# Chunked state-space sequence mixer with gating, feed-forward and residual output

A Trainium2 kernel in raw Bass, and a series of changes to it. Each change is traced through the code, then its result is given.

The kernel works through the sequence 512 tokens per iteration, and each engine runs its own `loop` of a `main` part, which on the compute engines goes over 8 head groups, and a `tail` that stores one iteration's results and prepares the next. The PE projects, transposes and contracts into eight PSUM banks, the Scalar engine evaluates Exp, Ln and the other functions, the Vector engine does the arithmetic on banks and SBUF, GpSimd masks, combines and fades the state, and the sync engine moves `xn` and `res`. After the set-up, every dependency is a semaphore made by `count`, which declares a fixed number of events per iteration. The sync engine first adds one iteration's worth of events to each, so that `at(it, k)` names event k of iteration `it` and everything of iteration 0 counts as done. Buffers and banks are reused within an iteration, so a wait often guards a later write against an earlier read.

## The inputs

The reference program's inputs, by name, type and shape:

~~~text
L0_attn_u: float32 [4, 4096, 512]
L0_attn_W_in: float32 [2288, 512]
L0_attn_dt_bias: float32 [32]
L0_attn_B_bias: float32 [32, 64]
L0_attn_C_bias: float32 [32, 64]
L0_attn_Bn_w: float32 [64]
L0_attn_Cn_w: float32 [64]
L0_attn_D: float32 [32]
L0_attn_W_out: float32 [512, 1024]
L0_ffn_Win: float32 [512, 64]
L0_ffn_bin_: float32 [64]
L0_ffn_W1: float32 [64, 16]
L0_ffn_b1: float32 [64, 16]
L0_ffn_W2: float32 [64, 16]
L0_ffn_b2: float32 [64]
L0_ffn_Wout: float32 [64, 512]
L0_ffn_bout: float32 [512]
~~~

## The kernel

This version passes the check below. Parts that the changes do not touch are left out, as marked.

~~~python
from contextlib import ExitStack
import numpy as np
import concourse.bass as bass
from concourse import mybir
F32, F32R, F16, I32 = mybir.dt.float32, mybir.dt.float32r, mybir.dt.float16, mybir.dt.int32
ALU = mybir.AluOpType
ACT = mybir.ActivationFunctionType
AX_X = mybir.AxisListType.X
RMAX = bass.bass_isa.ReduceOp.max
P = 128
NB, T = 4, 128
TOK = NB * T
DM, KD = 512, 4
NH, HD, DS = 32, 32, 64
DI = NH * HD
HG = 4
NG = NH // HG
ROPE = 16
MID, INNER = 64, 16
NF = DS + 2 * ROPE + 1
WCOLS = 2 * DI + 3 * P
C_DTA, C_BC, C_FFN = 2 * DI, 2 * DI + P, 2 * DI + 2 * P
A_FLOOR, EPS = 1e-4, 1e-5
XN_SCALE, W_SCALE = 256.0, 4096.0
MAGIC = 1.5 * 2.0**23
TWO_PI_HI, TWO_PI_LO = 6.28125, 2 * np.pi - 6.28125
SIN_MAX = 3.1415925
A_LEAST = 1e-18
PC = {}
# ... lines 30 to 33 left out
N_PCOLS = sum(n for _, n in PC.values())
CC = {}
# ... lines 36 to 38 left out
N_CONST = sum(n for _, n in CC.values())
# ... lines 40 to 65 left out
    def __init__(self, sem, events, unit=1):
        self.sem, self.events, self.unit = sem, events, unit
    def at(self, it, k):
        return it * (self.events * self.unit) + k * self.unit
def mixer(nc, u, w_in, w_out, w_ffn, pcols, bout, mh_bias, consts, scanmask, out, n_iter):
    with ExitStack() as ctx:
        def sb(name, shape, dt=F32):
            return ctx.enter_context(nc.sbuf_tensor(name, shape, dt))
        def sem(name):
            return ctx.enter_context(nc.semaphore(name))
        counts = []
        def count(name, events, unit=1):
            c = Count(sem(name), events, unit)
            counts.append(c)
            return c
# ... lines 81 to 135 left out
        banks = [ctx.enter_context(nc.psum_tensor(f"bank{i}", [P, TOK], F32)) for i in range(8)]
# ... lines 137 to 139 left out
        def col(name, i=0, rows=slice(0, P)):
            a, _ = PC[name]
            return pc[rows, a + i:a + i + 1]
        def const(name, rows=slice(0, P)):
            a, n = CC[name]
            return cst[rows, a:a + n]
# ... lines 146 to 159 left out
        dt_ok, decay_rate, ea_ok, a_ok, lna_ok = count("dt_ok", 2), count("decay_rate", 1), count("ea_ok", 1), count("a_ok", 2), count("lna_ok", 1)
        cum_ok, cum_hi, cum_lo = count("cum_ok", 1), count("cum_hi", 2), count("cum_lo", 2)
        wd_ok, we_ok, gdt_ok, hm_ok, hm_mm, gw_ok = count("wd_ok", 1), count("we_ok", 1), count("gdt_ok", 1), count("hm_ok", 1), count("hm_mm", 1), count("gw_ok", 1)
        dend_ok, dend_mm, dec_ok = count("dend_ok", NB), count("dend_mm", 1), count("dec_ok", 1)
        sq_ok, ms_mm, ms_ln, rms_ok, bcn_ok = count("sq_ok", 1), count("ms_mm", 1), count("ms_ln", 1), count("rms_ok", 1), count("bcn_ok", 1)
        cos_mm, sin_mm, cos_ok, sinx_ok = count("cos_mm", 1), count("sin_mm", 1), count("cos_ok", 1), count("sinx_ok", 1)
        dup_mm, share, top_ok, ft_mm, ft_ok = count("dup_mm", 4), count("share", 6), count("top_ok", 1), count("ft_mm", 1), count("ft_ok", 1)
        s_ok, relu_ok, acc_ok = count("s_ok", 2), count("relu_ok", INNER), count("acc_ok", INNER)
        x_mm, z_mm, xt_ok, tr_mm, xs_ok = count("x_mm", NG), count("z_mm", NG), count("xt_ok", NG), count("tr_mm", NG), count("xs_ok", 2 * NG)
        ez_ok, sig_ok, gate_ok = count("ez_ok", NG), count("sig_ok", 2 * NG), count("gate_ok", NG)
        h1_ok, h2_ok = count("h1_ok", 4 * NG), count("h2_ok", 4 * NG)
        diff_mm, cb_mm, exp_ok, mask_ok, s_mul = count("diff_mm", 2 * NG), count("cb_mm", 2 * NG), count("exp_ok", 2 * NG), count("mask_ok", 2 * NG), count("s_mul", 2 * NG)
        pool_step, dve_step, sp_step = sem("pool_step"), sem("dve_step"), sem("sp_step")
        y_mm, t1_ok, yc_ok = count("y_mm", 2 * NG), count("t1_ok", 2 * NG), count("yc_ok", 2 * NG)
        e_mm, e_ok = count("e_mm", NG), count("e_ok", NG)
        dx_ok, ysum_ok, y_ok = count("dx_ok", NG), count("ysum_ok", NG), count("y_ok", NG)
        f_mm, fs_ok, h_mm, faded, state_ok = count("f_mm", NG), count("fs_ok", NG), count("h_mm", NG), count("faded", NG), count("state_ok", 2 * NG)
        out_mm, res_ok, out_ok = count("out_mm", NB), count("res_ok", NB), count("out_ok", NB)
        res_in = [count(f"res_in{i}", 2, 16) for i in range(2)]
        stored = [count(f"stored{i}", 2, 16) for i in range(2)]
        def wait(eng, c, it, k):
            eng.wait_ge(c.sem, c.at(it, k))
        def loop(eng, main, tail):
            tail(0, False, True)
            if n_iter > 1:
                with eng.Fori(1, n_iter) as it:
                    main(it, True)
                    tail(it, True, True)
            main(n_iter, False)
            tail(n_iter, True, False)
# ... lines 190 to 199 left out
        def _(sp):
            for c in counts:
                sp.sem_inc(c.sem, c.events * c.unit)
            for i, k in enumerate(stage_blocks[:2]):
                sp.dma_start(stage[i], w_in_k[k]).then_inc(stage_in[i % 2], 16)
            sp.dma_start(cst[:, :], consts).then_inc(loaded, 16)
            sp.dma_start(pc[:, :], pcols).then_inc(loaded, 16)
            sp.dma_start(scan_keep[:, :], scanmask).then_inc(loaded, 16)
            sp.dma_start(bout_bc[:, :], bout.broadcast_to([P, DM])).then_inc(loaded, 16)
            sp.dma_start(mh[DS:DS + ROPE, :, :], mh_bias[0:1].broadcast_to([ROPE, NH, DS])).then_inc(loaded, 16)
            sp.dma_start(mh[DS + ROPE:NF, :, :], mh_bias[1:2].broadcast_to([ROPE + 1, NH, DS])).then_inc(loaded, 16)
            sp.dma_start(mh[0:DS, :, :], mh_bias[1:2].broadcast_to([DS, NH, DS])).then_inc(loaded, 16)
            sp.dma_start(wo[:, :, :], w_out.rearrange("(k p) n -> p k n", p=P)).then_inc(loaded, 16)
            sp.dma_start(wf[:, :], w_ffn).then_inc(loaded, 16)
            for i, k in enumerate(stage_blocks):
                if 2 <= i < 4:
                    sp.wait_ge(absmax_done, i - 1)
                    sp.dma_start(stage[i % 2], w_in_k[k]).then_inc(stage_in[i % 2], 16)
                if i >= 4:
                    sp.wait_ge(lo_done, i - 3)
                    sp.dma_start(stage[i % 2], w_in_k[k]).then_inc(stage_in[i % 2], 16)
            def sp_wait(c, it, k):
                wait(sp, c, it, k)
                sp.sem_inc(sp_step, 1)
            def load_u(n):
                sp_wait(normed, n - 1, NB)
                sp_wait(xt_mm, n - 1, KD)
                sp_wait(gdt_ok, n - 1, 1)
                sp_wait(a_ok, n - 1, 2)
                sp_wait(sin_ok, n - 1, 1)
                sp.dma_start(xn[:, :, :], u_chunk[n - 1]).then_inc(u_in.sem, 16)
            def main(it, pre):
                if pre:
                    load_u(it + 1)
                for b in range(2):
                    sp_wait(stored[b], it, 0)
                    sp.dma_start(res[:, b, :], u_chunk[it - 1, :, b, :]).then_inc(res_in[b].sem, 16)
            def tail(it, outs, pre):
                if not outs:
                    load_u(1)
                    return
                for b in range(NB):
                    sp_wait(out_ok, it, b + 1)
                    sp.dma_start(out_chunk[it - 1, :, b, :], res[:, b % 2, :]).then_inc(stored[b % 2].sem, 16)
                    if b < 2:
                        sp_wait(stored[b], it, 1)
                        sp.dma_start(res[:, b, :], u_chunk[it - 1, :, b + 2, :]).then_inc(res_in[b].sem, 16)
            loop(sp, main, tail)
            for b in range(2):
                sp_wait(stored[b], n_iter, 2)
        @block.gpsimd
        def _(pool):
            pool.wait_ge(absmax_done, KD)
            pool.wait_ge(scale_done, 1)
            nc.gpsimd.partition_all_reduce(scales[:, 9:10], scales[:, 8:9], P, RMAX).then_inc(allmax_done, 1)
            pool.wait_ge(lo_done, KD)
            nc.gpsimd.memset(state[:, :, :, :], 0.0).then_inc(st_zero, 1)
            def mask(it, n):
                wait(pool, exp_ok, it, n)
                pool.sem_inc(pool_step, 1)
                v = decay[:, (n - 1) % 2].rearrange("p j b q t -> p (j b q) t")
                nc.gpsimd.affine_select(out=v, in_=v, compare_op=ALU.is_ge, fill=0.0, base=0,
                                        pattern=[[0, 8], [1, T]], channel_multiplier=-1).then_inc(mask_ok.sem, 1)
            def finish(it, g):
                wait(pool, xt_ok, it, g + 1)
                wait(pool, y_ok, it, g)
                pool.sem_inc(pool_step, 1)
                nc.gpsimd.tensor_scalar(dx[:, :], x_t[:, g % 2, :], col("D", g), None, ALU.mult).then_inc(dx_ok.sem, 1)
                wait(pool, dx_ok, it, g + 1)
                wait(pool, yc_ok, it, 2 * g + 2)
                nc.gpsimd.tensor_tensor(dx[:, :], dx[:, :], yc[:, :], ALU.add).then_inc(ysum_ok.sem, 1)
                wait(pool, ysum_ok, it, g + 1)
                wait(pool, gate_ok, it, g + 1)
                wait(pool, out_mm, it, 0)
                nc.gpsimd.tensor_tensor(y[:, g, :], dx[:, :], gate[:, g % 2, :], ALU.mult).then_inc(y_ok.sem, 1)
            def main(it, pre):
                for g in range(NG):
                    mask(it, 2 * g + 1)
                    if g:
                        finish(it, g - 1)
                    mask(it, 2 * g + 2)
                    wait(pool, y_mm, it, 2 * g + 2)
                    wait(pool, dec_ok, it, 1)
                    wait(pool, state_ok, it, 2 * (g + 1) - 2 * NG)
                    s = state[:, g * HG:(g + 1) * HG]
                    d = dec[:, :, g * HG:(g + 1) * HG].rearrange("p b h -> p h b").unsqueeze(3).broadcast_to([P, HG, NB, HD])
                    nc.gpsimd.tensor_tensor(s, s, d, ALU.mult).then_inc(faded.sem, 1)
                finish(it, NG - 1)
            def tail(it, outs, pre):
                if not outs:
                    pool.wait_ge(st_zero, 1)
                    return
                for b in range(NB):
                    wait(pool, res_in[b % 2], it, b // 2 + 1)
                    nc.gpsimd.tensor_tensor(res[:, b % 2, :], res[:, b % 2, :], bout_bc[:, :], ALU.add).then_inc(res_ok.sem, 1)
            pool.wait_ge(loaded, 16 * n_loads)
            loop(pool, main, tail)
        @block.scalar
        def _(act):
# ... lines 299 to 303 left out
            def norm(n):
                wait(act, bn2, n, NB)
                nc.scalar.activation(nt[:, 0, :], mv[:, :, 1], ACT.Ln, bias=col("eps")).then_inc(var_ln.sem, 1)
                wait(act, var_ln, n, 1)
                wait(act, normed, n - 1, NB)
                nc.scalar.activation(nt[:, 1, :], nt[:, 0, :], ACT.Exp, scale=-0.5).then_inc(rstd0.sem, 1)
            def exp_diff(it, n):
                wait(act, diff_mm, it, n)
                wait(act, y_mm, it, n - 2)
                v = decay[:, (n - 1) % 2]
                for j in range(2):
                    e = nc.scalar.activation(v[:, j], dbank[j][:, :].rearrange("p (b q t) -> p b q t", b=2, q=2), ACT.Exp)
                e.then_inc(exp_ok.sem, 1)
            def x_out(it, g):
                wait(act, x_mm, it, g + 1)
                wait(act, dx_ok, it, g - 1)
                wait(act, tr_mm, it, g - 1)
                nc.scalar.activation(x_t[:, g % 2, :], gp0[:, :], ACT.Copy, scale=ds_col).then_inc(xt_ok.sem, 1)
            def z_exp(it, g):
                wait(act, z_mm, it, g + 1)
                wait(act, gate_ok, it, g)
                nc.scalar.activation(sig[:, :], gp1[:, :], ACT.Exp, scale=nds_col).then_inc(ez_ok.sem, 1)
            def e_out(it, g):
                wait(act, e_mm, it, g + 1)
                wait(act, yc_ok, it, 2 * g - 2)
                nc.scalar.activation(ecum[:, g % 2, :], cA[:, :], ACT.Exp).then_inc(e_ok.sem, 1)
            def hidden(it, j):
                wait(act, s_ok, it, 2)
                wait(act, acc_ok, it, j - 1)
                nc.scalar.activation(relu[:, j % 2, :], s_mid[:, :], ACT.Relu, bias=col("b1", j),
                                     scale=col("W1", j)).then_inc(relu_ok.sem, 1)
            def main(it, pre):
                for g in range(NG):
                    exp_diff(it, 2 * g + 1)
                    if g + 1 < NG:
                        x_out(it, g + 1)
                    exp_diff(it, 2 * g + 2)
                    hidden(it, 2 * g)
                    hidden(it, 2 * g + 1)
                    if g + 1 < NG:
                        z_exp(it, g + 1)
                    if g == NG - 2 and pre:
                        norm(it + 1)
                    wait(act, f_mm, it, g + 1)
                    wait(act, h_mm, it, g)
                    nc.scalar.activation(fs[:, :, :], gp0[0:NF, :].rearrange("p (b c) -> p b c", b=NB),
                                         ACT.Copy).then_inc(fs_ok.sem, 1)
                    if g + 1 < NG:
                        e_out(it, g + 1)
            def tail(it, outs, pre):
# ... lines 354 to 359 left out
                for k in range(KD):
                    wait(act, xt_mm, n, k + 1)
                    nc.scalar.activation(x_hi[:, k, :], xt_bank[k][:, :], ACT.Copy).then_inc(hi_ok.sem, 1)
                wait(act, dta_mm, n, 1)
                wait(act, xt_mm, n, KD)
                nc.scalar.activation(xb, gp0[0:64, :], ACT.Identity, bias=col("dtbias", 0, slice(0, 64)),
                                     scale=scales[0:64, 0:1]).then_inc(xb_ok.sem, 1)
                wait(act, xb_ok, n, 1)
                nc.scalar.activation(lg, xb, ACT.Abs).then_inc(soft.sem, 1)
                wait(act, soft, n, 1)
                nc.scalar.activation(lg, lg, ACT.Exp, scale=-1.0).then_inc(soft.sem, 1)
                wait(act, soft, n, 2)
                nc.scalar.activation(lg, lg, ACT.Ln, bias=1.0).then_inc(soft.sem, 1)
# ... lines 373 to 375 left out
                wait(act, dup_mm, n - 1, 4)
                nc.scalar.activation(rms_a[:, :], gp1[:, :], ACT.Square, scale=ds_col).then_inc(sq_ok.sem, 1)
                wait(act, ffn_mm, n, 1)
                wait(act, relu_ok, it, INNER)
                for h in range(2):
                    r = slice(MID * h, MID * h + MID)
                    nc.scalar.activation(s_mid[r, :], dA[r, h * 256:h * 256 + 256], ACT.Identity,
                                         bias=col("bin", 0, r), scale=scales[r, 0:1]).then_inc(s_ok.sem, 1)
                wait(act, angle, n, 7)
                wait(act, ft_mm, n - 1, 1)
                wait(act, sin_mm, n - 1, 1)
                nc.scalar.activation(feat[DS:DS + 2 * ROPE, :], th, ACT.Sin).then_inc(sin_ok.sem, 1)
                nc.scalar.preload_act_table_set("natural_log_exp_and_others")
                wait(act, decay_rate, n, 1)
                nc.scalar.activation(av, av, ACT.Exp, scale=-1.0).then_inc(ea_ok.sem, 1)
                wait(act, a_ok, n, 2)
                nc.scalar.activation(av, av, ACT.Ln).then_inc(lna_ok.sem, 1)
                wait(act, cum_ok, n, 1)
                wait(act, diff_mm, it, 2 * NG)
                wait(act, e_mm, it, NG)
                wait(act, dend_ok, it, NB)
                nc.scalar.activation(cum_r[0:NH, :], cum, ACT.Copy).then_inc(cum_hi.sem, 1)
                nc.scalar.activation(ncum_r[0:NH, :], cum, ACT.Copy, scale=-1.0).then_inc(cum_hi.sem, 1)
                wait(act, wd_ok, n, 1)
                nc.scalar.activation(wd, wd, ACT.Exp).then_inc(we_ok.sem, 1)
                wait(act, ms_mm, n, 1)
                wait(act, gate_ok, it, NG)
                nc.scalar.activation(rms_b[:, :], dB[:, :], ACT.Ln, bias=col("eps")).then_inc(ms_ln.sem, 1)
                wait(act, ms_ln, n, 1)
                nc.scalar.activation(rms_b[:, :], rms_b[:, :], ACT.Exp, scale=-0.5).then_inc(rms_ok.sem, 1)
                wait(act, cos_mm, n, 1)
                wait(act, h2_ok, it, 4 * NG)
                nc.scalar.activation(cosx[:, :], gp0[:, :], ACT.Identity, bias=col("onerow")).then_inc(cos_ok.sem, 1)
                wait(act, sin_mm, n, 1)
                nc.scalar.activation(sinx[:, :], gp1[:, :], ACT.Copy).then_inc(sinx_ok.sem, 1)
                wait(act, hm_mm, n, 1)
                wait(act, xs_ok, it, 2 * NG)
                nc.scalar.activation(gw[:, :, :], gp0[:, 0:NB * 2 * NH].rearrange("p (b h) -> p b h", b=NB),
# ... lines 414 to 416 left out
                nc.scalar.activation(dec[:, :, :], gp1[:, 0:NB * NH].rearrange("p (b h) -> p b h", b=NB),
                                     ACT.Exp).then_inc(dec_ok.sem, 1)
                wait(act, share, n, 3)
                nc.scalar.activation(feat[0:DS, :], bshare[0:DS, :], ACT.Copy).then_inc(top_ok.sem, 1)
                wait(act, ft_mm, n, 1)
                wait(act, f_mm, it, NG)
                nc.scalar.activation(feat_t[:, :, :], dB[:, 0:NB * NF].rearrange("p (b f) -> p b f", b=NB),
                                     ACT.Copy).then_inc(ft_ok.sem, 1)
                x_out(n, 0)
                wait(act, share, n, 6)
                z_exp(n, 0)
                e_out(n, 0)
            loop(act, main, tail)
        @block.vector
        def _(dve):
            dve.wait_ge(loaded, 16 * n_loads)
            nc.vector.tensor_tensor(mh[:, :, :], mh[:, :, :], const("mmask", slice(0, NF)).unsqueeze(1).broadcast_to([NF, NH, DS]),
                                    ALU.mult).then_inc(mh_done, 1)
            dve.wait_ge(mh_done, 1)
            nc.vector.tensor_tensor(mh[:, :, :], mh[:, :, :], const("mone", slice(0, NF)).unsqueeze(1).broadcast_to([NF, NH, DS]),
                                    ALU.add).then_inc(mh_done, 1)
            nc.vector.tensor_copy(ind_r[:, :], const("ind", slice(0, 64))).then_inc(ind_ready, 1)
            nc.vector.tensor_copy(ind_ch[:, :, :], const("ind", slice(0, 64)).unsqueeze(2).broadcast_to([64, NH, HD])).then_inc(ind_ready, 1)
            nc.vector.tensor_scalar(ones_r[:, :], const("ident", slice(0, 64)), 0.0, 1.0, ALU.mult, ALU.add).then_inc(ind_ready, 1)
            nc.vector.memset(feat[96:128, :], 1.0).then_inc(ind_ready, 1)
            for i in range(KD):
                dve.wait_ge(stage_in[i % 2], 16 * (i // 2 + 1))
                nc.vector.tensor_reduce(scales[:, 4 + i:5 + i], stage[i % 2], AX_X, ALU.max,
                                        apply_absolute_value=True).then_inc(absmax_done, 1)
            dve.wait_ge(absmax_done, KD)
            nc.vector.tensor_reduce(scales[:, 8:9], scales[:, 4:8], AX_X, ALU.max).then_inc(scale_done, 1)
            dve.wait_ge(allmax_done, 1)
# ... lines 449 to 451 left out
            nc.vector.tensor_scalar(scales[:, 11:12].bitcast(I32), scales[:, 10:11].bitcast(I32), -1.0, float(254 << 23),
                                    ALU.mult, ALU.add).then_inc(scale_done, 1)
            undo = 1.0 / (XN_SCALE * W_SCALE)
            nc.vector.tensor_scalar(ds_col, scales[:, 10:11], undo, None, ALU.mult).then_inc(scale_done, 1)
            nc.vector.tensor_scalar(nds_col, scales[:, 10:11], -undo, None, ALU.mult).then_inc(scale_done, 1)
            nc.vector.tensor_scalar(wds_col, scales[:, 10:11], undo, col("normw"), ALU.mult, ALU.mult).then_inc(scale_done, 1)
            dve.wait_ge(scale_done, 6)
            for i, (k, s) in enumerate(split_blocks):
                dve.wait_ge(stage_in[s], 16 * (i // 2 + 2))
                nc.vector.tensor_scalar(stage[s], stage[s], scales[:, 11:12], W_SCALE, ALU.mult, ALU.mult).then_inc(stage_scaled, 1)
                dve.wait_ge(hi_done, i + 1)
                nc.vector.tensor_tensor(w_lo[:, k, :], stage[s], w_hi[:, k, :], ALU.subtract).then_inc(lo_done, 1)
            def norm(n):
                wait(dve, u_in, n, 1)
                for b in range(NB):
                    nc.vector.bn_stats(stats[:, b, :], xn[:, b, :]).then_inc(bn1.sem, 1)
                for b in range(NB):
                    wait(dve, bn1, n, b + 1)
                    dve.sem_inc(dve_step, 1)
                    nc.vector.bn_aggr(mv[:, b, :], stats[:, b, :]).then_inc(bn2.sem, 1)
                wait(dve, rstd0, n, 1)
                nc.vector.tensor_tensor(nt[:, 2, :], nt[:, 1, :], nt[:, 1, :], ALU.mult).then_inc(newton.sem, 1)
                wait(dve, newton, n, 1)
                nc.vector.scalar_tensor_tensor(out=nt[:, 3, :], in0=mv[:, :, 1], scalar=col("eps"), in1=nt[:, 2, :],
                                               op0=ALU.add, op1=ALU.mult).then_inc(newton.sem, 1)
                wait(dve, newton, n, 2)
                nc.vector.tensor_scalar(nt[:, 4, :], nt[:, 3, :], -0.5 * XN_SCALE, 1.5 * XN_SCALE, ALU.mult, ALU.add).then_inc(newton.sem, 1)
                wait(dve, newton, n, 3)
                nc.vector.tensor_tensor(nt[:, 0, :], nt[:, 4, :], nt[:, 1, :], ALU.mult).then_inc(newton.sem, 1)
                wait(dve, newton, n, 4)
                for b in range(NB):
                    nc.vector.tensor_scalar(xn[:, b, :], xn[:, b, :], mv[:, b, 0:1], nt[:, 0, b:b + 1],
                                            ALU.subtract, ALU.mult).then_inc(normed.sem, 1)
            def heads(it, g, q):
                slot, pair = g % 2, 2 * g + q
                if q == 0:
                    wait(dve, y_mm, it, 2 * g - 2)
                for which, (dst, base, ca, cb) in enumerate(((bh, bshare, "cA_B", "cB_B"), (ch, cshare, "cA_C", "cB_C"))):
                    k = 4 * g + 2 * q + which + 1
                    nc.vector.scalar_tensor_tensor(out=dst[:, slot, q, :], in0=cosx[:, :], scalar=col(ca, pair),
                                                   in1=base[:, :], op0=ALU.mult, op1=ALU.add).then_inc(h1_ok.sem, 1)
                    wait(dve, h1_ok, it, k)
                    nc.vector.scalar_tensor_tensor(out=dst[:, slot, q, :], in0=sinx[:, :], scalar=col(cb, pair),
                                                   in1=dst[:, slot, q, :], op0=ALU.mult, op1=ALU.add).then_inc(h2_ok.sem, 1)
            def scale_x(it, g):
                wait(dve, tr_mm, it, g + 1)
                wait(dve, f_mm, it, g - 1)
                wait(dve, gw_ok, it, 1)
                src = gp0[:, :].rearrange("p (b h d) -> p b h d", b=NB, h=HG)
                for i in range(2):
                    w = gw[:, :, i * NH + g * HG:i * NH + (g + 1) * HG].unsqueeze(3).broadcast_to([P, NB, HG, HD])
                    nc.vector.tensor_tensor(xs[:, g % 2, i].rearrange("p b (h d) -> p b h d", h=HG), src, w,
                                            ALU.mult).then_inc(xs_ok.sem, 1)
            def silu(it, g):
                wait(dve, ez_ok, it, g + 1)
                nc.vector.tensor_scalar(sig[:, :], sig[:, :], 1.0, None, ALU.add).then_inc(sig_ok.sem, 1)
                wait(dve, sig_ok, it, 2 * g + 1)
                nc.vector.reciprocal(sig[:, :], sig[:, :]).then_inc(sig_ok.sem, 1)
                wait(dve, sig_ok, it, 2 * g + 2)
                wait(dve, y_ok, it, g - 1)
                nc.vector.scalar_tensor_tensor(out=gate[:, g % 2, :], in0=gp1[:, :], scalar=ds_col, in1=sig[:, :],
                                               op0=ALU.mult, op1=ALU.mult).then_inc(gate_ok.sem, 1)
            def scores(it, n):
                wait(dve, cb_mm, it, n)
                wait(dve, mask_ok, it, n)
                for j in range(2):
                    v = decay[:, (n - 1) % 2, j].rearrange("p b q t -> p (b q t)")
                    m = nc.vector.tensor_tensor(v, cbank[j][:, :], v, ALU.mult)
                m.then_inc(s_mul.sem, 1)
            def combine(it, g, i):
                n = 2 * g + i + 1
                half = slice(i * 256, i * 256 + 256)
                wait(dve, y_mm, it, n)
                wait(dve, e_ok, it, g + 1)
                if i == 0:
                    wait(dve, ysum_ok, it, g)
                nc.vector.tensor_tensor(yc[:, half], ybank[i][:, 256:512], ecum[:, g % 2, half], ALU.mult).then_inc(t1_ok.sem, 1)
                wait(dve, t1_ok, it, n)
                nc.vector.tensor_tensor(yc[:, half], ybank[i][:, 0:256], yc[:, half], ALU.add).then_inc(yc_ok.sem, 1)
            def update_state(it, g):
                wait(dve, h_mm, it, g + 1)
                wait(dve, faded, it, g + 1)
                for j in range(2):
                    r = slice(DS * j, DS * j + DS)
                    s = state[r, g * HG + j:(g + 1) * HG:2].rearrange("p q b d -> p q (b d)")
                    nc.vector.tensor_tensor(s, gp1[r, 0:256].rearrange("p (q c) -> p q c", q=2), s,
                                            ALU.add).then_inc(state_ok.sem, 1)
            def hidden(it, j):
                wait(dve, relu_ok, it, j + 1)
                if j == 0:
                    wait(dve, out_mm, it, 0)
                    nc.vector.tensor_scalar(acc[:, :], relu[:, 0, :], col("W2", 0), col("b2"), ALU.mult, ALU.add).then_inc(acc_ok.sem, 1)
                else:
                    wait(dve, acc_ok, it, j)
                    nc.vector.scalar_tensor_tensor(out=acc[:, :], in0=relu[:, j % 2, :], scalar=col("W2", j), in1=acc[:, :],
                                                   op0=ALU.mult, op1=ALU.add).then_inc(acc_ok.sem, 1)
            def main(it, pre):
                for g in range(NG):
                    scores(it, 2 * g + 1)
                    if g:
                        update_state(it, g - 1)
                    if g + 1 < NG:
                        heads(it, g + 1, 0)
                    scores(it, 2 * g + 2)
                    combine(it, g, 0)
                    if g + 1 < NG:
                        scale_x(it, g + 1)
                        heads(it, g + 1, 1)
                        silu(it, g + 1)
                    hidden(it, 2 * g)
                    hidden(it, 2 * g + 1)
                    if g == NG - 2 and pre:
                        norm(it + 1)
                    combine(it, g, 1)
            def out_sum(it, b):
                wait(dve, out_mm, it, b + 1)
                wait(dve, res_ok, it, b + 1)
                nc.vector.tensor_tensor(res[:, b % 2, :], ybank[b % 2][:, :], res[:, b % 2, :], ALU.add).then_inc(out_ok.sem, 1)
            def tail(it, outs, pre):
# ... lines 571 to 620 left out
                wait(dve, lna_ok, n, 1)
                nc.vector.tensor_tensor_scan(cum, scan_keep[:, :], av, 0.0, ALU.mult, ALU.add).then_inc(cum_ok.sem, 1)
                wait(dve, cum_hi, n, 2)
                nc.vector.tensor_tensor(cum_r[NH:64, :], cum, cum_r[0:NH, :].bitcast(F32), ALU.subtract).then_inc(cum_lo.sem, 1)
# ... lines 625 to 630 left out
                for b in range(NB):
                    nc.vector.tensor_scalar(dend_r[:, b, :], ind_r[:, :].bitcast(F32),
                                            cum_r[:, (b + 1) * T - 1:(b + 1) * T].bitcast(F32), None, ALU.mult).then_inc(dend_ok.sem, 1)
                wait(dve, we_ok, n, 1)
                wait(dve, gdt_ok, n, 1)
                nc.vector.tensor_tensor(hm[NH:64, :], wd, hm[0:NH, :], ALU.mult).then_inc(hm_ok.sem, 1)
                if outs:
                    out_sum(it, 0)
                wait(dve, rms_ok, n, 1)
                nc.vector.scalar_tensor_tensor(out=rms_a[:, :], in0=gp1[:, :], scalar=wds_col, in1=rms_b[:, :],
                                               op0=ALU.mult, op1=ALU.mult).then_inc(bcn_ok.sem, 1)
                if outs:
                    out_sum(it, 1)
                for k, (straight, swapped, dst) in enumerate(((dB, cA, bshare), (cB, dA, cshare))):
                    wait(dve, sinx_ok, n, 1)
                    wait(dve, cos_ok, n, 1)
                    wait(dve, dup_mm, n, 2 * k + 2)
                    if k:
                        wait(dve, share, n, 3)
                    nc.vector.tensor_tensor(dst[:, :], swapped[:, :], sinx[:, :], ALU.mult).then_inc(share.sem, 1)
                    nc.vector.tensor_tensor(rms_b[:, :], straight[:, :], cosx[:, :], ALU.mult).then_inc(share.sem, 1)
                    wait(dve, share, n, 3 * k + 2)
                    nc.vector.tensor_tensor(dst[:, :], dst[:, :], rms_b[:, :], ALU.add).then_inc(share.sem, 1)
                wait(dve, share, n, 6)
                heads(n, 0, 0)
                heads(n, 0, 1)
                if outs:
                    out_sum(it, 2)
# ... lines 659 to 663 left out
        def _(pe):
            mm = nc.tensor.matmul
            def project(bank, c0):
                for k in range(KD):
                    for i, (w, x) in enumerate(((w_hi, x_hi), (w_hi, x_lo), (w_lo, x_hi))):
                        m = mm(bank[:, :], w[:, k, c0:c0 + P], x[:, k, :], start=(k == 0 and i == 0),
                               stop=(k == KD - 1 and i == 2))
                return m
            def diff(it, n):
                g, i = (n - 1) // 2, (n - 1) % 2
                if g == 0 and i == 0:
                    wait(pe, cum_lo, it, 2)
                    wait(pe, share, it, 6)
                    wait(pe, ft_ok, it, 1)
                wait(pe, exp_ok, it, n - 1)
# ... lines 679 to 723 left out
            def turn_x(it, g):
                wait(pe, xt_ok, it, g + 1)
                for b in range(NB):
                    m = nc.tensor.transpose(gp0[:, b * P:(b + 1) * P], x_t[:, g % 2, b * T:(b + 1) * T], const("ident"))
                m.then_inc(tr_mm.sem, 1)
            def spread_cum(it, g):
                mm(cA[:, :], ind_ch[:, g * HG:(g + 1) * HG, :].rearrange("p h d -> p (h d)"), cum_r[:, :],
                   start=True, stop=True).then_inc(e_mm.sem, 1)
            def to_heads(it, g):
                wait(pe, fs_ok, it, g + 1)
                for h in range(HG):
                    q, j = h // 2, h % 2
                    m = mm(gp1[DS * j:DS * j + DS, q * 128:q * 128 + 128].rearrange("p (b d) -> p b d", b=NB),
                           mh[:, g * HG + h, :], fs[:, :, HD * h:HD * h + HD], start=True, stop=True, skip_group_check=True)
                m.then_inc(h_mm.sem, 1)
            def main(it, pre):
                for g in range(NG):
                    diff(it, 2 * g + 1)
                    products(it, 2 * g + 1)
                    if g:
                        wait(pe, gate_ok, it, g + 1)
                        to_heads(it, g - 1)
                    if g + 1 < NG:
                        if g:
                            wait(pe, fs_ok, it, g)
                        else:
                            wait(pe, xs_ok, it, 2)
                        project(gp0, (g + 1) * P).then_inc(x_mm.sem, 1)
                    diff(it, 2 * g + 2)
                    outputs(it, 2 * g + 1)
                    products(it, 2 * g + 2)
                    if g + 1 < NG:
                        turn_x(it, g + 1)
                        if g:
                            wait(pe, state_ok, it, 2 * g)
                        else:
                            wait(pe, gate_ok, it, 1)
                        project(gp1, DI + (g + 1) * P).then_inc(z_mm.sem, 1)
                    outputs(it, 2 * g + 2)
                    if g + 1 < NG:
                        wait(pe, xs_ok, it, 2 * g + 4)
                    else:
                        wait(pe, fs_ok, it, g)
                    wait(pe, ft_ok, it, 1)
                    for b in range(NB):
                        m = mm(gp0[0:NF, b * P:(b + 1) * P], feat_t[:, b, :], xs[:, g % 2, 1, b, :], start=True,
                               stop=True, skip_group_check=True)
                    m.then_inc(f_mm.sem, 1)
                    if g + 1 < NG:
                        spread_cum(it, g + 1)
            def project_out(it, b):
                bank, tok = ybank[b % 2], b * T
                wait(pe, y_ok, it, NG)
                wait(pe, acc_ok, it, INNER)
                if b < 2:
                    wait(pe, yc_ok, it, 2 * NG - 1 + b)
                else:
                    wait(pe, out_ok, it, b - 1)
                for k in range(NG):
                    mm(bank[:, :], y[:, k, tok:tok + T], wo[:, k, :], start=(k == 0), stop=False)
                r = slice(MID * (b // 2), MID * (b // 2) + MID)
                mm(bank[:, :], acc[r, (b % 2) * T:(b % 2 + 1) * T], wf[r, :], start=False, stop=True).then_inc(out_mm.sem, 1)
            def tail(it, outs, pre):
# ... lines 787 to 806 left out
                if pre:
                    wait(pe, sq_ok, n, 1)
                    mm(dB[:, :], const("mean"), rms_a[:, :], start=True, stop=True).then_inc(ms_mm.sem, 1)
                if outs:
                    project_out(it, 1)
                if pre:
                    wait(pe, sin_ok, n, 1)
                    wait(pe, xb_ok, n, 1)
                    wait(pe, trap_e, n, 1)
                    wait(pe, angle, n, 1)
                    r = slice(DS, DS + 2 * ROPE)
                    mm(gp0[:, :], const("selcos", r), feat[r, :], start=True, stop=True).then_inc(cos_mm.sem, 1)
                    wait(pe, bcn_ok, n, 1)
                    mm(gp1[:, :], const("selsin", r), feat[r, :], start=True, stop=True).then_inc(sin_mm.sem, 1)
                    wait(pe, ms_ln, n, 1)
                    wait(pe, s_ok, n, 2)
                    for bank, name in ((dB, "dupB"), (cA, "dupBs"), (cB, "dupC"), (dA, "dupCs")):
                        mm(bank[:, :], const(name), rms_a[:, :], start=True, stop=True).then_inc(dup_mm.sem, 1)
                if outs:
                    project_out(it, 2)
                if pre:
                    wait(pe, cos_ok, n, 1)
                    wait(pe, hm_ok, n, 1)
                    wait(pe, sinx_ok, n, 1)
                    wait(pe, dend_ok, n, NB)
                    mm(gp1[:, 0:NB * NH], ones_r[:, :], dend_r[:, :, :].rearrange("p b h -> p (b h)"), start=True,
                       stop=True).then_inc(dend_mm.sem, 1)
                    for b in range(NB):
                        m = nc.tensor.transpose(gp0[:, b * 64:(b + 1) * 64], hm[:, b * T:(b + 1) * T], const("ident", slice(0, 64))[:, 0:64])
                    m.then_inc(hm_mm.sem, 1)
                    wait(pe, top_ok, n, 1)
                    for b in range(NB):
                        m = nc.tensor.transpose(dB[:, b * NF:(b + 1) * NF], feat[0:NF, b * T:(b + 1) * T],
                                                const("ident", slice(0, NF))[:, 0:NF])
                    m.then_inc(ft_mm.sem, 1)
                if outs:
                    project_out(it, 3)
                if pre:
                    wait(pe, gw_ok, n, 1)
                    project(gp0, 0).then_inc(x_mm.sem, 1)
                    wait(pe, dec_ok, n, 1)
                    project(gp1, DI).then_inc(z_mm.sem, 1)
                    wait(pe, share, n, 6)
                    spread_cum(n, 0)
                    turn_x(n, 0)
            pe.wait_ge(loaded, 16 * n_loads)
            pe.wait_ge(ind_ready, 4)
            pe.wait_ge(mh_done, 2)
            pe.wait_ge(lo_done, KD)
            pe.wait_ge(st_zero, 1)
            loop(pe, main, tail)
_OUTS = [((4, 4096, DM), 'float32')]
# ... lines 859 to 889 left out
def kernel(**inputs):
# ... lines 891 to 894 left out
    for name, a in layout(inputs).items():
        a = np.ascontiguousarray(a)
        arrays[f"in_{name}_dram"] = a
        args.append(nc.dram_tensor(f"in_{name}_dram", a.shape, mybir.dt.from_np(a.dtype), kind="ExternalInput").ap())
    for i, (shape, dtype) in enumerate(_OUTS):
        args.append(nc.dram_tensor(f"out_{i}_dram", shape, mybir.dt.from_np(np.dtype(dtype)), kind="ExternalOutput").ap())
# ... lines 901 to 904 left out
~~~

## The check

Each version is built for the chip and then run in the instruction-level simulator with its race detector on. The run must end, and the outputs must be finite and agree with the reference within bounds. A version can fail by a data race (a PSUM bank conflict among them), a semaphore race, a deadlock, NaN or inf, wrong values, a read of memory that it has not written, or a refusal by the build. The simulator fills memory that was never written with NaN and refuses most reads of bytes that still belong to an earlier tile.

## Change 1, to the kernel above

~~~diff
--- before.py
+++ after.py
@@ -319,10 +319,14 @@
                 wait(act, dx_ok, it, g - 1)
                 wait(act, tr_mm, it, g - 1)
                 nc.scalar.activation(x_t[:, g % 2, :], gp0[:, :], ACT.Copy, scale=ds_col).then_inc(xt_ok.sem, 1)
-            def z_exp(it, g):
+            def sigmoid(it, g):
                 wait(act, z_mm, it, g + 1)
                 wait(act, gate_ok, it, g)
-                nc.scalar.activation(sig[:, :], gp1[:, :], ACT.Exp, scale=nds_col).then_inc(ez_ok.sem, 1)
+                nc.scalar.activation(sig[:, :], gp1[:, :], ACT.Exp, scale=nds_col).then_inc(sig_ok.sem, 1)
+                wait(act, sig_ok, it, 3 * g + 1)
+                nc.scalar.activation(sig[:, :], sig[:, :], ACT.Ln, bias=1.0).then_inc(sig_ok.sem, 1)
+                wait(act, sig_ok, it, 3 * g + 2)
+                nc.scalar.activation(sig[:, :], sig[:, :], ACT.Exp, scale=-1.0).then_inc(sig_ok.sem, 1)
             def e_out(it, g):
                 wait(act, e_mm, it, g + 1)
                 wait(act, yc_ok, it, 2 * g - 2)
@@ -341,7 +345,7 @@
                     hidden(it, 2 * g)
                     hidden(it, 2 * g + 1)
                     if g + 1 < NG:
-                        z_exp(it, g + 1)
+                        sigmoid(it, g + 1)
                     if g == NG - 2 and pre:
                         norm(it + 1)
                     wait(act, f_mm, it, g + 1)
@@ -424,7 +428,7 @@
                                      ACT.Copy).then_inc(ft_ok.sem, 1)
                 x_out(n, 0)
                 wait(act, share, n, 6)
-                z_exp(n, 0)
+                sigmoid(n, 0)
                 e_out(n, 0)
             loop(act, main, tail)
         @block.vector
@@ -503,11 +507,7 @@
                     nc.vector.tensor_tensor(xs[:, g % 2, i].rearrange("p b (h d) -> p b h d", h=HG), src, w,
                                             ALU.mult).then_inc(xs_ok.sem, 1)
             def silu(it, g):
-                wait(dve, ez_ok, it, g + 1)
-                nc.vector.tensor_scalar(sig[:, :], sig[:, :], 1.0, None, ALU.add).then_inc(sig_ok.sem, 1)
-                wait(dve, sig_ok, it, 2 * g + 1)
-                nc.vector.reciprocal(sig[:, :], sig[:, :]).then_inc(sig_ok.sem, 1)
-                wait(dve, sig_ok, it, 2 * g + 2)
+                wait(dve, sig_ok, it, 3 * g + 3)
                 wait(dve, y_ok, it, g - 1)
                 nc.vector.scalar_tensor_tensor(out=gate[:, g % 2, :], in0=gp1[:, :], scalar=ds_col, in1=sig[:, :],
                                                op0=ALU.mult, op1=ALU.mult).then_inc(gate_ok.sem, 1)
~~~

This change moves the sigmoid from the Vector engine to the Scalar engine, where `sigmoid` computes it as Exp, Ln and Exp in place on `sig`, with each step counted on `sig_ok`. Two things are to be checked: whether the increments of `sig_ok` in one iteration equal the events that its `count` declares, and whether each first Exp writes `sig` only after `silu` has read the previous group's values.

`count("sig_ok", 2 * NG)` declares 16 events, with `NG` = 8, and the sync engine adds 16 at the start. `sigmoid` increments three times per group, so an iteration adds 24. In iteration 1 the targets 16 + 3g + 3 match, and group 7 of `silu` leaves at 40. In iteration 2 `silu` waits for 32 + 3g + 3, which is 35 for group 0 and 38 for group 1. Both are met before that iteration's first Exp.

The first Exp stands behind `wait(act, gate_ok, it, g)`. `silu` adds one `gate_ok` per group, 8 against 8 declared, so the previous group's read is ordered.

The miscount breaks `silu` itself. Its tie to the projection into `gp1` ran through the Scalar engine's wait on `z_mm` and then `sig_ok`; its other wait, on `y_ok`, guards `gate`. The Vector engine can therefore read `gp1` while the PE writes that bank, a collision by the Trainium skill's PSUM page. The waits inside `sigmoid` also pass early, but only after `z_mm`, so this read comes first.

Verdict: it fails with a data race.

Result: the version failed with a data race.

~~~text
PsumBankConflict: PSUM bank conflict (core 0): DVE READ(bank1) and the earlier PE WRITE(bank1) both use PSUM bank 1, partitions 0-31, and nothing orders them: the earlier instruction is PE instruction #1064 and engine DVE is only synchronized with PE instructions through #1044. Two engines may not access one 2048-byte PSUM bank within the same 32-partition quadrant at the same time, reads included and whether or not their bytes overlap (here partitions 0-127 on PE and 0-127 on DVE): the bank is one single-ported RAM per partition and the hardware does not arbitrate. On trn2 the NEFF runs to completion and NRT reports TRAINIUM_NC_ERROR_TYPE_PSUM_COLLISION (NRT_EXEC_COMPLETED_WITH_ERR, code 1004), a colliding read can return corrupted data and a colliding Activation or DVE write is mostly dropped; measured for every pairing of a PE write, an Activation read or write and a DVE read or write in one block, clean across quadrants and across banks. Order the two with a semaphore wait, or put them on different banks. (neuron-cc's scheduler fences such pairs, in a pass concourse does not run; Tile serializes the accesses to each PSUM bank.)
[cut]
~~~

## Change 2, to the kernel above

~~~diff
--- before.py
+++ after.py
@@ -169,7 +169,7 @@
         ez_ok, sig_ok, gate_ok = count("ez_ok", NG), count("sig_ok", 2 * NG), count("gate_ok", NG)
         h1_ok, h2_ok = count("h1_ok", 4 * NG), count("h2_ok", 4 * NG)
         diff_mm, cb_mm, exp_ok, mask_ok, s_mul = count("diff_mm", 2 * NG), count("cb_mm", 2 * NG), count("exp_ok", 2 * NG), count("mask_ok", 2 * NG), count("s_mul", 2 * NG)
-        pool_step, dve_step, sp_step = sem("pool_step"), sem("dve_step"), sem("sp_step")
+        pool_step = sem("pool_step")
         y_mm, t1_ok, yc_ok = count("y_mm", 2 * NG), count("t1_ok", 2 * NG), count("yc_ok", 2 * NG)
         e_mm, e_ok = count("e_mm", NG), count("e_ok", NG)
         dx_ok, ysum_ok, y_ok = count("dx_ok", NG), count("ysum_ok", NG), count("y_ok", NG)
@@ -218,35 +218,32 @@
                 if i >= 4:
                     sp.wait_ge(lo_done, i - 3)
                     sp.dma_start(stage[i % 2], w_in_k[k]).then_inc(stage_in[i % 2], 16)
-            def sp_wait(c, it, k):
-                wait(sp, c, it, k)
-                sp.sem_inc(sp_step, 1)
             def load_u(n):
-                sp_wait(normed, n - 1, NB)
-                sp_wait(xt_mm, n - 1, KD)
-                sp_wait(gdt_ok, n - 1, 1)
-                sp_wait(a_ok, n - 1, 2)
-                sp_wait(sin_ok, n - 1, 1)
+                wait(sp, normed, n - 1, NB)
+                wait(sp, xt_mm, n - 1, KD)
+                wait(sp, gdt_ok, n - 1, 1)
+                wait(sp, a_ok, n - 1, 2)
+                wait(sp, sin_ok, n - 1, 1)
                 sp.dma_start(xn[:, :, :], u_chunk[n - 1]).then_inc(u_in.sem, 16)
             def main(it, pre):
                 if pre:
                     load_u(it + 1)
                 for b in range(2):
-                    sp_wait(stored[b], it, 0)
+                    wait(sp, stored[b], it, 0)
                     sp.dma_start(res[:, b, :], u_chunk[it - 1, :, b, :]).then_inc(res_in[b].sem, 16)
             def tail(it, outs, pre):
                 if not outs:
                     load_u(1)
                     return
                 for b in range(NB):
-                    sp_wait(out_ok, it, b + 1)
+                    wait(sp, out_ok, it, b + 1)
                     sp.dma_start(out_chunk[it - 1, :, b, :], res[:, b % 2, :]).then_inc(stored[b % 2].sem, 16)
                     if b < 2:
-                        sp_wait(stored[b], it, 1)
+                        wait(sp, stored[b], it, 1)
                         sp.dma_start(res[:, b, :], u_chunk[it - 1, :, b + 2, :]).then_inc(res_in[b].sem, 16)
             loop(sp, main, tail)
             for b in range(2):
-                sp_wait(stored[b], n_iter, 2)
+                wait(sp, stored[b], n_iter, 2)
         @block.gpsimd
         def _(pool):
             pool.wait_ge(absmax_done, KD)
@@ -263,7 +260,6 @@
             def finish(it, g):
                 wait(pool, xt_ok, it, g + 1)
                 wait(pool, y_ok, it, g)
-                pool.sem_inc(pool_step, 1)
                 nc.gpsimd.tensor_scalar(dx[:, :], x_t[:, g % 2, :], col("D", g), None, ALU.mult).then_inc(dx_ok.sem, 1)
                 wait(pool, dx_ok, it, g + 1)
                 wait(pool, yc_ok, it, 2 * g + 2)
@@ -467,7 +463,7 @@
                     nc.vector.bn_stats(stats[:, b, :], xn[:, b, :]).then_inc(bn1.sem, 1)
                 for b in range(NB):
                     wait(dve, bn1, n, b + 1)
-                    dve.sem_inc(dve_step, 1)
+                    dve.sem_inc(pool_step, 1)
                     nc.vector.bn_aggr(mv[:, b, :], stats[:, b, :]).then_inc(bn2.sem, 1)
                 wait(dve, rstd0, n, 1)
                 nc.vector.tensor_tensor(nt[:, 2, :], nt[:, 1, :], nt[:, 1, :], ALU.mult).then_inc(newton.sem, 1)
@@ -645,8 +641,6 @@
                     wait(dve, sinx_ok, n, 1)
                     wait(dve, cos_ok, n, 1)
                     wait(dve, dup_mm, n, 2 * k + 2)
-                    if k:
-                        wait(dve, share, n, 3)
                     nc.vector.tensor_tensor(dst[:, :], swapped[:, :], sinx[:, :], ALU.mult).then_inc(share.sem, 1)
                     nc.vector.tensor_tensor(rms_b[:, :], straight[:, :], cosx[:, :], ALU.mult).then_inc(share.sem, 1)
                     wait(dve, share, n, 3 * k + 2)
@@ -827,13 +821,13 @@
                 if pre:
                     wait(pe, cos_ok, n, 1)
                     wait(pe, hm_ok, n, 1)
+                    for b in range(NB):
+                        m = nc.tensor.transpose(gp0[:, b * 64:(b + 1) * 64], hm[:, b * T:(b + 1) * T], const("ident", slice(0, 64))[:, 0:64])
+                    m.then_inc(hm_mm.sem, 1)
                     wait(pe, sinx_ok, n, 1)
                     wait(pe, dend_ok, n, NB)
                     mm(gp1[:, 0:NB * NH], ones_r[:, :], dend_r[:, :, :].rearrange("p b h -> p (b h)"), start=True,
                        stop=True).then_inc(dend_mm.sem, 1)
-                    for b in range(NB):
-                        m = nc.tensor.transpose(gp0[:, b * 64:(b + 1) * 64], hm[:, b * T:(b + 1) * T], const("ident", slice(0, 64))[:, 0:64])
-                    m.then_inc(hm_mm.sem, 1)
                     wait(pe, top_ok, n, 1)
                     for b in range(NB):
                         m = nc.tensor.transpose(dB[:, b * NF:(b + 1) * NF], feat[0:NF, b * T:(b + 1) * T],
~~~

This change drops the step increments in the sync engine's waits and in `finish`, has the Vector engine increment `pool_step`, removes a wait on `share`, and issues the `hm` transposes earlier. Two things are to be checked: whether the transposes write `gp0` only after `cosx` has been read from it, and whether the second write of `rms_b` is ordered after the addition that reads its first contents.

The Scalar engine reads `gp0` for `cosx` in the instruction that increments `cos_ok`. The moved transposes stand behind `wait(pe, cos_ok, n, 1)` and `wait(pe, hm_ok, n, 1)`, so that read of the bank is complete and `hm` is written. `hm_mm` still gets one increment per iteration.

Each pass of the loop over k adds three `share` events: the product into `dst`, the product into `rms_b`, and the addition that reads `rms_b`. The first pass waits for event 2 and issues the addition, which is event 3. The second pass now waits on `sinx_ok`, `cos_ok` and `dup_mm` 4, counts of Scalar and PE work that say nothing of event 3. Its next wait on `share`, for event 5, stands after the write.

So `rms_b` is overwritten with only `share` events 1 and 2 known complete, a write unordered against the addition's read. On a chip the strict FIFO queue issues the write after the addition, with a 512-column product between the two, but the race detector requires a semaphore.

Verdict: it fails with a data race.

Result: the version failed with a data race.

~~~text
RaceCondition: Single-core race (core 0)
WRITE(sig) without proper synchronization with prior op READ(sig) which is DVE instruction #74, but this WRITE is only synchronized with DVE instructions through #73.
Prior Instruction I-1523 : DVE TensorTensor wait:S[share]>=8 out=[dt.float32@bshare_set:[[512, 128], [1, 512]]] in=[dt.float32@bshare_set:[[512, 128], [1, 512]], dt.float32@sig_set:[[512, 128], [1, 512]]] op=AluOpType.add  update:S[share]++1
Current Instruction I-1528 : DVE TensorTensor out=[dt.float32@sig_set:[[512, 128], [1, 512]]] in=[dt.float32@bank5_set:[[512, 128], [1, 512]], dt.float32@cosx_set:[[512, 128], [1, 512]]] op=AluOpType.mult  update:S[share]++1
~~~

## Change 3, to the kernel above

~~~diff
--- before.py
+++ after.py
@@ -467,7 +467,7 @@
                     nc.vector.bn_stats(stats[:, b, :], xn[:, b, :]).then_inc(bn1.sem, 1)
                 for b in range(NB):
                     wait(dve, bn1, n, b + 1)
-                    dve.sem_inc(dve_step, 1)
+                    dve.sem_inc(pool_step, 1)
                     nc.vector.bn_aggr(mv[:, b, :], stats[:, b, :]).then_inc(bn2.sem, 1)
                 wait(dve, rstd0, n, 1)
                 nc.vector.tensor_tensor(nt[:, 2, :], nt[:, 1, :], nt[:, 1, :], ALU.mult).then_inc(newton.sem, 1)
@@ -645,8 +645,6 @@
                     wait(dve, sinx_ok, n, 1)
                     wait(dve, cos_ok, n, 1)
                     wait(dve, dup_mm, n, 2 * k + 2)
-                    if k:
-                        wait(dve, share, n, 3)
                     nc.vector.tensor_tensor(dst[:, :], swapped[:, :], sinx[:, :], ALU.mult).then_inc(share.sem, 1)
                     nc.vector.tensor_tensor(rms_b[:, :], straight[:, :], cosx[:, :], ALU.mult).then_inc(share.sem, 1)
                     wait(dve, share, n, 3 * k + 2)
~~~

This change makes the Vector engine's `norm` increment `pool_step` in place of `dve_step`, and removes the wait on `share` between the two passes that build `bshare` and `cshare`. Two things are to be checked: whether `pool_step` may be incremented by two engines with no order between them, and whether the second pass writes `rms_b` only after the first pass's addition has read it.

`pool_step` is made by `sem`, not `count`. It is no member of `counts` and has no `at`, so it carries no event number for `wait` to target. `norm` adds 1 to it four times, each time after `wait(dve, bn1, n, b + 1)`, and GpSimd adds its own steps. No instruction waits on `pool_step`, and `bn_aggr` still follows its wait, so this place holds.

For k = 0 the Vector engine waits for `share` event 2 and issues the addition into `bshare`, which reads `rms_b` and is event 3. For k = 1 it waits on `sinx_ok`, `cos_ok` and `dup_mm` event 4. The first two were already met in the first pass, and the third counts PE matmuls. It then issues the product into `cshare` and the product that writes `rms_b`.

At that write the engine has waited for no more than event 2, so the addition's read of `rms_b` is not ordered before it. Program order on the Vector engine's queue is no completion wait for the race detector. On a chip the strict FIFO queue issues the write after the addition, with a full product in between, but that is not a semaphore.

Verdict: it fails with a data race.

Result: the version failed with a data race.

~~~text
RaceCondition: Single-core race (core 0)
WRITE(sig) without proper synchronization with prior op READ(sig) which is DVE instruction #74, but this WRITE is only synchronized with DVE instructions through #73.
Prior Instruction I-1567 : DVE TensorTensor wait:S[share]>=8 out=[dt.float32@bshare_set:[[512, 128], [1, 512]]] in=[dt.float32@bshare_set:[[512, 128], [1, 512]], dt.float32@sig_set:[[512, 128], [1, 512]]] op=AluOpType.add  update:S[share]++1
Current Instruction I-1572 : DVE TensorTensor out=[dt.float32@sig_set:[[512, 128], [1, 512]]] in=[dt.float32@bank5_set:[[512, 128], [1, 512]], dt.float32@cosx_set:[[512, 128], [1, 512]]] op=AluOpType.mult  update:S[share]++1
~~~

## Change 4, to the kernel above

This one passes the check and is taken as given; a later change starts from it.

~~~diff
--- before.py
+++ after.py
@@ -232,21 +232,21 @@
                 if pre:
                     load_u(it + 1)
                 for b in range(2):
-                    sp_wait(stored[b], it, 0)
+                    wait(sp, stored[b], it, 0)
                     sp.dma_start(res[:, b, :], u_chunk[it - 1, :, b, :]).then_inc(res_in[b].sem, 16)
             def tail(it, outs, pre):
                 if not outs:
                     load_u(1)
                     return
                 for b in range(NB):
-                    sp_wait(out_ok, it, b + 1)
+                    wait(sp, out_ok, it, b + 1)
                     sp.dma_start(out_chunk[it - 1, :, b, :], res[:, b % 2, :]).then_inc(stored[b % 2].sem, 16)
                     if b < 2:
-                        sp_wait(stored[b], it, 1)
+                        wait(sp, stored[b], it, 1)
                         sp.dma_start(res[:, b, :], u_chunk[it - 1, :, b + 2, :]).then_inc(res_in[b].sem, 16)
             loop(sp, main, tail)
             for b in range(2):
-                sp_wait(stored[b], n_iter, 2)
+                wait(sp, stored[b], n_iter, 2)
         @block.gpsimd
         def _(pool):
             pool.wait_ge(absmax_done, KD)
@@ -263,7 +263,6 @@
             def finish(it, g):
                 wait(pool, xt_ok, it, g + 1)
                 wait(pool, y_ok, it, g)
-                pool.sem_inc(pool_step, 1)
                 nc.gpsimd.tensor_scalar(dx[:, :], x_t[:, g % 2, :], col("D", g), None, ALU.mult).then_inc(dx_ok.sem, 1)
                 wait(pool, dx_ok, it, g + 1)
                 wait(pool, yc_ok, it, 2 * g + 2)
~~~

## Change 5, on top of change 4

~~~diff
--- before.py
+++ after.py
@@ -169,7 +169,7 @@
         ez_ok, sig_ok, gate_ok = count("ez_ok", NG), count("sig_ok", 2 * NG), count("gate_ok", NG)
         h1_ok, h2_ok = count("h1_ok", 4 * NG), count("h2_ok", 4 * NG)
         diff_mm, cb_mm, exp_ok, mask_ok, s_mul = count("diff_mm", 2 * NG), count("cb_mm", 2 * NG), count("exp_ok", 2 * NG), count("mask_ok", 2 * NG), count("s_mul", 2 * NG)
-        pool_step, dve_step, sp_step = sem("pool_step"), sem("dve_step"), sem("sp_step")
+        pool_step = sem("pool_step")
         y_mm, t1_ok, yc_ok = count("y_mm", 2 * NG), count("t1_ok", 2 * NG), count("yc_ok", 2 * NG)
         e_mm, e_ok = count("e_mm", NG), count("e_ok", NG)
         dx_ok, ysum_ok, y_ok = count("dx_ok", NG), count("ysum_ok", NG), count("y_ok", NG)
@@ -218,15 +218,12 @@
                 if i >= 4:
                     sp.wait_ge(lo_done, i - 3)
                     sp.dma_start(stage[i % 2], w_in_k[k]).then_inc(stage_in[i % 2], 16)
-            def sp_wait(c, it, k):
-                wait(sp, c, it, k)
-                sp.sem_inc(sp_step, 1)
             def load_u(n):
-                sp_wait(normed, n - 1, NB)
-                sp_wait(xt_mm, n - 1, KD)
-                sp_wait(gdt_ok, n - 1, 1)
-                sp_wait(a_ok, n - 1, 2)
-                sp_wait(sin_ok, n - 1, 1)
+                wait(sp, normed, n - 1, NB)
+                wait(sp, xt_mm, n - 1, KD)
+                wait(sp, gdt_ok, n - 1, 1)
+                wait(sp, a_ok, n - 1, 2)
+                wait(sp, sin_ok, n - 1, 1)
                 sp.dma_start(xn[:, :, :], u_chunk[n - 1]).then_inc(u_in.sem, 16)
             def main(it, pre):
                 if pre:
@@ -466,7 +463,7 @@
                     nc.vector.bn_stats(stats[:, b, :], xn[:, b, :]).then_inc(bn1.sem, 1)
                 for b in range(NB):
                     wait(dve, bn1, n, b + 1)
-                    dve.sem_inc(dve_step, 1)
+                    dve.sem_inc(pool_step, 1)
                     nc.vector.bn_aggr(mv[:, b, :], stats[:, b, :]).then_inc(bn2.sem, 1)
                 wait(dve, rstd0, n, 1)
                 nc.vector.tensor_tensor(nt[:, 2, :], nt[:, 1, :], nt[:, 1, :], ALU.mult).then_inc(newton.sem, 1)
@@ -826,13 +823,13 @@
                 if pre:
                     wait(pe, cos_ok, n, 1)
                     wait(pe, hm_ok, n, 1)
+                    for b in range(NB):
+                        m = nc.tensor.transpose(gp0[:, b * 64:(b + 1) * 64], hm[:, b * T:(b + 1) * T], const("ident", slice(0, 64))[:, 0:64])
+                    m.then_inc(hm_mm.sem, 1)
                     wait(pe, sinx_ok, n, 1)
                     wait(pe, dend_ok, n, NB)
                     mm(gp1[:, 0:NB * NH], ones_r[:, :], dend_r[:, :, :].rearrange("p b h -> p (b h)"), start=True,
                        stop=True).then_inc(dend_mm.sem, 1)
-                    for b in range(NB):
-                        m = nc.tensor.transpose(gp0[:, b * 64:(b + 1) * 64], hm[:, b * T:(b + 1) * T], const("ident", slice(0, 64))[:, 0:64])
-                    m.then_inc(hm_mm.sem, 1)
                     wait(pe, top_ok, n, 1)
                     for b in range(NB):
                         m = nc.tensor.transpose(dB[:, b * NF:(b + 1) * NF], feat[0:NF, b * T:(b + 1) * T],
~~~

This change removes `sp_step` and `dve_step`, uses plain waits in `load_u`, has the Vector engine increment `pool_step`, and issues the `hm` transposes before the `dend_r` matmul. Two things are to be checked: whether increments of `pool_step` from two engines leave every wait's meaning intact, and whether the waits on `cos_ok` and `hm_ok` cover everything that the transposes into `gp0` depend on.

`pool_step` comes from `sem`, so it has no event number and is not preset among `counts`. The Vector engine adds 1 to it after each of the four `bn1` waits, where it added to `dve_step` before, and GpSimd adds in `mask`. No instruction waits on `pool_step`, and `bn_aggr` stays behind `bn1`. `load_u` keeps its five targets: `normed` `NB`, `xt_mm` `KD`, `gdt_ok` 1, `a_ok` 2 and `sin_ok` 1, all ahead of the load into `xn`. The waits mean what they meant.

The transposes read `hm` and write `gp0`. `hm_ok` is counted on the product that reads `hm[0:NH, :]` and writes `hm[NH:64, :]`, so both halves are in place. `cos_ok` is counted on the Scalar read of `gp0` into `cosx`; the reads before it, such as the one into `xb`, were awaited ahead of the `selcos` matmul, which is unchanged. The bank is therefore free.

`hm_mm` still has one increment, on the last transpose, and the Scalar engine reads `gp0` into `gw` behind it. The next projection into `gp0` waits on `gw_ok`. The `dend_r` matmul keeps its waits and its own event `dend_mm`.

Verdict: it passes the check.

Result: the version passed the check.

## Change 6, on top of change 5

~~~diff
--- before.py
+++ after.py
@@ -395,7 +395,6 @@
                 wait(act, wd_ok, n, 1)
                 nc.scalar.activation(wd, wd, ACT.Exp).then_inc(we_ok.sem, 1)
                 wait(act, ms_mm, n, 1)
-                wait(act, gate_ok, it, NG)
                 nc.scalar.activation(rms_b[:, :], dB[:, :], ACT.Ln, bias=col("eps")).then_inc(ms_ln.sem, 1)
                 wait(act, ms_ln, n, 1)
                 nc.scalar.activation(rms_b[:, :], rms_b[:, :], ACT.Exp, scale=-0.5).then_inc(rms_ok.sem, 1)
~~~

This change removes the Scalar engine's wait on `gate_ok` before the Ln that reads `dB` and writes `rms_b`. Two things are to be checked: whether the chain of waits that leads to `ms_mm` already includes every `gate_ok` event of the iteration before, and whether all other earlier accesses to the bytes of `rms_b` are complete when the Ln writes them.

In `main` the PE runs `wait(pe, gate_ok, it, g + 1)` for g from 1 to 7, so its last target is event 8, the full `NG`. `loop` puts `tail(it, ...)` after `main(it, ...)` on every engine, and in the PE's tail the `mean` matmul into `dB` increments `ms_mm`. That matmul starts only after event 8 has arrived. `ms_mm` has one event per iteration, so `wait(act, ms_mm, n, 1)` needs exactly this matmul. The removed line asked for the same event 8, so the Ln still follows it. In `tail(0, False, True)` the target 0 * 8 + 8 is the starting value.

The previous tail used `rms_b` for the Ln and Exp, for the Vector product into `rms_a`, and for the `share` passes, whose last addition is event 6. There the Scalar engine ran `wait(act, share, n, 6)` before `z_exp(n, 0)`, so it has already seen that addition complete. `silu` finishes each group with the instruction counted on `gate_ok`, so its reads are closed by event 8 as well. The Exp in place still waits on `ms_ln`.

Verdict: it passes the check.

Result: the version passed the check.

## Change 7, to the kernel above

~~~diff
--- before.py
+++ after.py
@@ -166,7 +166,7 @@
         dup_mm, share, top_ok, ft_mm, ft_ok = count("dup_mm", 4), count("share", 6), count("top_ok", 1), count("ft_mm", 1), count("ft_ok", 1)
         s_ok, relu_ok, acc_ok = count("s_ok", 2), count("relu_ok", INNER), count("acc_ok", INNER)
         x_mm, z_mm, xt_ok, tr_mm, xs_ok = count("x_mm", NG), count("z_mm", NG), count("xt_ok", NG), count("tr_mm", NG), count("xs_ok", 2 * NG)
-        ez_ok, sig_ok, gate_ok = count("ez_ok", NG), count("sig_ok", 2 * NG), count("gate_ok", NG)
+        sig_ok, gate_ok = count("sig_ok", 3 * NG), count("gate_ok", NG)
         h1_ok, h2_ok = count("h1_ok", 4 * NG), count("h2_ok", 4 * NG)
         diff_mm, cb_mm, exp_ok, mask_ok, s_mul = count("diff_mm", 2 * NG), count("cb_mm", 2 * NG), count("exp_ok", 2 * NG), count("mask_ok", 2 * NG), count("s_mul", 2 * NG)
         pool_step, dve_step, sp_step = sem("pool_step"), sem("dve_step"), sem("sp_step")
@@ -319,10 +319,14 @@
                 wait(act, dx_ok, it, g - 1)
                 wait(act, tr_mm, it, g - 1)
                 nc.scalar.activation(x_t[:, g % 2, :], gp0[:, :], ACT.Copy, scale=ds_col).then_inc(xt_ok.sem, 1)
-            def z_exp(it, g):
+            def sigmoid(it, g):
                 wait(act, z_mm, it, g + 1)
                 wait(act, gate_ok, it, g)
-                nc.scalar.activation(sig[:, :], gp1[:, :], ACT.Exp, scale=nds_col).then_inc(ez_ok.sem, 1)
+                nc.scalar.activation(sig[:, :], gp1[:, :], ACT.Exp, scale=nds_col).then_inc(sig_ok.sem, 1)
+                wait(act, sig_ok, it, 3 * g + 1)
+                nc.scalar.activation(sig[:, :], sig[:, :], ACT.Ln, bias=1.0).then_inc(sig_ok.sem, 1)
+                wait(act, sig_ok, it, 3 * g + 2)
+                nc.scalar.activation(sig[:, :], sig[:, :], ACT.Exp, scale=-1.0).then_inc(sig_ok.sem, 1)
             def e_out(it, g):
                 wait(act, e_mm, it, g + 1)
                 wait(act, yc_ok, it, 2 * g - 2)
@@ -341,7 +345,7 @@
                     hidden(it, 2 * g)
                     hidden(it, 2 * g + 1)
                     if g + 1 < NG:
-                        z_exp(it, g + 1)
+                        sigmoid(it, g + 1)
                     if g == NG - 2 and pre:
                         norm(it + 1)
                     wait(act, f_mm, it, g + 1)
@@ -424,7 +428,7 @@
                                      ACT.Copy).then_inc(ft_ok.sem, 1)
                 x_out(n, 0)
                 wait(act, share, n, 6)
-                z_exp(n, 0)
+                sigmoid(n, 0)
                 e_out(n, 0)
             loop(act, main, tail)
         @block.vector
@@ -503,11 +507,7 @@
                     nc.vector.tensor_tensor(xs[:, g % 2, i].rearrange("p b (h d) -> p b h d", h=HG), src, w,
                                             ALU.mult).then_inc(xs_ok.sem, 1)
             def silu(it, g):
-                wait(dve, ez_ok, it, g + 1)
-                nc.vector.tensor_scalar(sig[:, :], sig[:, :], 1.0, None, ALU.add).then_inc(sig_ok.sem, 1)
-                wait(dve, sig_ok, it, 2 * g + 1)
-                nc.vector.reciprocal(sig[:, :], sig[:, :]).then_inc(sig_ok.sem, 1)
-                wait(dve, sig_ok, it, 2 * g + 2)
+                wait(dve, sig_ok, it, 3 * g + 3)
                 wait(dve, y_ok, it, g - 1)
                 nc.vector.scalar_tensor_tensor(out=gate[:, g % 2, :], in0=gp1[:, :], scalar=ds_col, in1=sig[:, :],
                                                op0=ALU.mult, op1=ALU.mult).then_inc(gate_ok.sem, 1)
~~~

This change computes the sigmoid on the Scalar engine as Exp, Ln and Exp in place on `sig`, removes `ez_ok`, and declares `sig_ok` with `3 * NG` events. Two things are to be checked: whether the `sig_ok` targets in `sigmoid` and `silu` match the increments in every iteration, and whether each write of `sig` is ordered after the earlier reads and writes of that buffer.

`sig_ok` has 3 * 8 = 24 events, and the sync engine adds 24 at the start. `sigmoid` increments three times per group: group 0 through `sigmoid(n, 0)`, groups 1 to 7 through `sigmoid(it, g + 1)`, 24 in all. Iteration 1 runs from 24 to 48, and 48 is `at(2, 0)`. Group g raises the count to 3g + 1, 3g + 2 and 3g + 3 above the base, which are the values that the Ln, the second Exp and `silu` wait for.

The first Exp writes `sig` behind `wait(act, gate_ok, it, g)`, and `gate_ok` is counted on the instruction in which `silu` reads `sig`. `wait(act, share, n, 6)` still precedes group 0. The Ln and the second Exp work in place, each behind the completion of the step before it, and `silu` reads behind the third step.

The first Exp also waits on `z_mm`, so the read of `gp1` in `silu` follows the projection and the Scalar engine's own read of that bank. exp(-ln(1 + e^-z)) equals 1/(1 + e^-z), so `gate` receives the same function.

Verdict: it passes the check.

Result: the version passed the check.
